# A change to a kernel

A Trainium2 kernel in Tile. Each change is traced through the code before it is run; then its result is given, and at the end why.

## The inputs

From the reference program:

~~~python
kernel_name = 'mk_seq_postln_d1_jaxref_r4_eec7fc'
_drawn_inputs = setup_inputs
def setup_inputs(seed: int=0):
    np.random.seed(seed)
    _w = jnp.asarray
    def _L0_attn_setup():
        import jax, jax.numpy as jnp
        import numpy as np
        B, T, C = (2, 512, 256)
        N_HEAD = 16
        HEAD_DIM = C // N_HEAD
        ATTN_MODE = 'local'
        LOCAL_ATTN_CTX = 64
        def build_mask(n, attn_mode, local_attn_ctx):
            i = jnp.arange(n)[:, None]
            j = jnp.arange(n)[None, :]
            causal = j <= i
            if attn_mode == 'all':
                return causal
            if attn_mode == 'local':
                return causal & (j >= i - local_attn_ctx)
            if attn_mode == 'strided':
                return causal & (j % local_attn_ctx == 0)
            raise ValueError(attn_mode)
        key = jax.random.key(seed)
        k1, k2, k3 = jax.random.split(key, 3)
        s = 0.02
        return {'x': jax.random.normal(k1, (B, T, C), dtype=jnp.float32), 'W_attn': jax.random.normal(k2, (C, 3 * C), dtype=jnp.float32) * s, 'b_attn': jnp.zeros((3 * C,), dtype=jnp.float32), 'W_proj': jax.random.normal(k3, (C, C), dtype=jnp.float32) * s, 'b_proj': jnp.zeros((C,), dtype=jnp.float32)}
    _L0_attn_in = _L0_attn_setup()
    def _L0_ffn_setup():
        import jax, jax.numpy as jnp
        import numpy as np
        LN_EPS = 1e-12
        key = jax.random.key(seed)
        ks = jax.random.split(key, 8)
        B, S, H, I, E = (4, 512, 256, 1024, 8)
        sH = 1.0 / np.sqrt(H)
        sI = 1.0 / np.sqrt(I)
        return {'hidden_states': jax.random.normal(ks[0], (B, S, H), dtype=jnp.float32), 'Wr': jax.random.uniform(ks[1], (E, H), jnp.float32, -sH, sH), 'W1': jax.random.uniform(ks[2], (E, H, I), jnp.float32, -sH, sH), 'b1': jax.random.uniform(ks[3], (E, I), jnp.float32, -sH, sH), 'Wo': jax.random.uniform(ks[4], (I, H), jnp.float32, -sI, sI), 'bo': jax.random.uniform(ks[5], (H,), jnp.float32, -sI, sI), 'gamma': jnp.ones((H,), jnp.float32), 'beta': jnp.zeros((H,), jnp.float32)}
    _L0_ffn_in = _L0_ffn_setup()
    _d = {'L0_attn_x': _L0_attn_in['x'], 'L0_attn_W_attn': _L0_attn_in['W_attn'], 'L0_attn_b_attn': _L0_attn_in['b_attn'], 'L0_attn_W_proj': _L0_attn_in['W_proj'], 'L0_attn_b_proj': _L0_attn_in['b_proj'], 'L0_ffn_Wr': _L0_ffn_in['Wr'], 'L0_ffn_W1': _L0_ffn_in['W1'], 'L0_ffn_b1': _L0_ffn_in['b1'], 'L0_ffn_Wo': _L0_ffn_in['Wo'], 'L0_ffn_bo': _L0_ffn_in['bo'], 'L0_ffn_gamma': _L0_ffn_in['gamma'], 'L0_ffn_beta': _L0_ffn_in['beta']}
    _x0 = _d['L0_attn_x']
    _d['L0_attn_x'] = jax.random.normal(jax.random.fold_in(jax.random.key(seed), 1), (2, 2048, 256), dtype=_x0.dtype)
    del _x0
    return _d
def setup_inputs(seed=0):
    import zlib
    import numpy as np
    out = dict(_drawn_inputs(seed))
    spreads = {'L0_attn_b_attn': (0.0, 0.1),
     'L0_attn_b_proj': (0.0, 0.1),
     'L0_ffn_gamma': (1.0, 0.2),
     'L0_ffn_beta': (0.0, 0.1)}
    factors = {'L0_attn_W_attn': 3.177, 'L0_ffn_b1': 8.0, 'L0_ffn_bo': 5.907}
    for name, (base, spread) in spreads.items():
        noise = np.random.default_rng([zlib.crc32(name.encode()), seed]).standard_normal(out[name].shape)
        drawn = base * np.exp(spread * noise) if base else spread * noise
        out[name] = jnp.asarray(drawn.astype(out[name].dtype))
    for name, factor in factors.items():
        out[name] = (out[name] * factor).astype(out[name].dtype)
    return out
~~~

## The kernel

This version passes the check below.

~~~python
from contextlib import ExitStack
import concourse.bass as bass
import concourse.tile as tile
from concourse import mybir
from concourse.bass import ds, ts
from concourse.masks import make_identity
from concourse._compat import with_exitstack
F32 = mybir.dt.float32
BF16 = mybir.dt.bfloat16
I32 = mybir.dt.int32
AF = mybir.ActivationFunctionType
ALU = mybir.AluOpType
AX = mybir.AxisListType
P = 128
CTX = 64
HD = 16
CH = 512
TPC = CH // P
NEG = -1.0e30
LN_EPS_BLOCK = 1e-5
LN_EPS_FFN = 1e-12
@with_exitstack
def kernel_body(
    ctx: ExitStack,
    tc: tile.TileContext,
    x: bass.AP,
    w_attn: bass.AP,
    b_attn: bass.AP,
    w_proj: bass.AP,
    b_proj: bass.AP,
    wr: bass.AP,
    w1: bass.AP,
    b1: bass.AP,
    wo: bass.AP,
    bo: bass.AP,
    gamma: bass.AP,
    beta: bass.AP,
    out: bass.AP,
):
    nc = tc.nc
    B, T, C = x.shape
    E, _, FF = w1.shape
    KC = C // P
    NH = C // HD
    NT = B * T // P
    TPB = T // P
    NF = FF // P
    NB = (B * T - E) // P + E
    GB = 3
    assert NB % GB == 0 and C == 256 and NH == 16
    xf = x.rearrange("b t c -> (b t) c")
    of = out.rearrange("b t c -> (b t) c")
    const = ctx.enter_context(tc.tile_pool(name="const", bufs=1))
    wpool = ctx.enter_context(tc.tile_pool(name="wpool", bufs=1))
    dram = ctx.enter_context(tc.tile_pool(name="dram", bufs=1, space=bass.MemoryType.DRAM))
    x1_d = dram.tile([B * T, C], F32, name="x1_d")
    ident = const.tile([P, P], F32, name="ident")
    make_identity(nc, ident)
    ident_b = const.tile([P, P], BF16, name="ident_b")
    nc.vector.tensor_copy(ident_b, ident)
    eps_block = const.tile([P, 1], F32, name="eps_block")
    nc.gpsimd.memset(eps_block, LN_EPS_BLOCK)
    eps_ffn = const.tile([P, 1], F32, name="eps_ffn")
    nc.gpsimd.memset(eps_ffn, LN_EPS_FFN)
    minus_half = const.tile([P, 1], F32, name="minus_half")
    nc.gpsimd.memset(minus_half, -0.5)
    logits = const.tile([P, NT, E], F32, name="logits")
    wrT = wpool.tile([P, KC, E], F32, name="wrT")
    def layernorm_scale(pool, mv, n, eps, name):
        sd = pool.tile([P, n], F32, tag="sd", name=f"sd_{name}")
        nc.scalar.activation(sd, mv[:, :, 1], AF.Sqrt, bias=eps, scale=1.0)
        rs = pool.tile([P, n], F32, tag="rs", name=f"rs_{name}")
        nc.vector.reciprocal(rs, sd)
        return rs
    with ExitStack() as att:
        aw = att.enter_context(tc.tile_pool(name="aw", bufs=1))
        xp = att.enter_context(tc.tile_pool(name="xp", bufs=2))
        p2 = att.enter_context(tc.tile_pool(name="p2", bufs=2))
        small = att.enter_context(tc.tile_pool(name="small", bufs=4))
        ps_s = att.enter_context(tc.tile_pool(name="ps_s", bufs=1, space=bass.MemoryType.PSUM))
        ps_t = att.enter_context(tc.tile_pool(name="ps_t", bufs=2, space=bass.MemoryType.PSUM))
        ps_m = att.enter_context(tc.tile_pool(name="ps_m", bufs=2, space=bass.MemoryType.PSUM))
        def psum(name):
            return ps_m.tile([P, 512], F32, tag="pm", name=name)
        def load_x(c):
            xt = xp.tile([P, TPC, C], F32, tag="xt", name=f"xt_{c}")
            nc.sync.dma_start(
                out=xt, in_=xf[ts(c, CH), :].rearrange("(j p) c -> p j c", p=P)
            )
            return xt
        xts = {0: load_x(0)}
        wa = aw.tile([P, KC, 3 * C], F32, name="wa")
        wav = w_attn.rearrange("(k p) f -> p k f", p=P)
        nc.sync.dma_start(out=wa[:, :, 0 : 2 * C], in_=wav[:, :, 0 : 2 * C])
        nc.sync.dma_start(out=wa[:, :, 2 * C : 3 * C], in_=wav[:, :, 2 * C : 3 * C])
        bst = aw.tile([3 * KC, P], F32, name="bst")
        nc.sync.dma_start(out=bst, in_=b_attn.rearrange("(g p) -> g p", p=P))
        wpj = aw.tile([P, KC, C], F32, name="wpj")
        nc.sync.dma_start(out=wpj, in_=w_proj.rearrange("(k p) f -> p k f", p=P))
        bv_bc = aw.tile([P, C], F32, name="bv_bc")
        nc.sync.dma_start(out=bv_bc, in_=b_attn[2 * C : 3 * C].partition_broadcast(P))
        bp_bc = aw.tile([P, C], F32, name="bp_bc")
        nc.sync.dma_start(out=bp_bc, in_=b_proj.partition_broadcast(P))
        wrs = aw.tile([E, C], F32, name="wrs")
        nc.sync.dma_start(out=wrs, in_=wr)
        bqkv = aw.tile([P, 3 * KC], F32, name="bqkv")
        pb = psum("pb")
        nc.tensor.transpose(pb[:, 0 : 3 * KC], bst, ident[0 : 3 * KC, 0 : 3 * KC])
        nc.vector.tensor_copy(bqkv, pb[:, 0 : 3 * KC])
        for k in range(KC):
            pw = psum(f"pw_{k}")
            nc.tensor.transpose(pw[:, 0:E], wrs[:, ts(k, P)], ident[0:E, 0:E])
            nc.vector.tensor_copy(wrT[:, k, :], pw[:, 0:E])
        par_i = aw.tile([P, 1], I32, name="par_i")
        nc.gpsimd.iota(par_i, pattern=[[0, 1]], base=0, channel_multiplier=1)
        nc.vector.tensor_scalar(par_i, par_i, HD, None, ALU.bitwise_and)
        par_f = aw.tile([P, 1], F32, name="par_f")
        nc.vector.tensor_copy(par_f, par_i)
        half = aw.tile([P, 2], F32, name="half")
        unit = HD**-0.5 / HD
        nc.vector.tensor_scalar(half[:, 0:1], par_f, -unit, HD**-0.5, ALU.mult, ALU.add)
        nc.vector.tensor_scalar(half[:, 1:2], par_f, unit, None, ALU.mult)
        bq1 = aw.tile([P, KC], F32, name="bq1")
        nc.vector.tensor_scalar(bq1, bqkv[:, 0:KC], half[:, 1:2], None, ALU.mult)
        low, high = slice(0, CTX), slice(CTX, P)
        row63 = aw.tile([P, 2], F32, name="row63")
        row_i = aw.tile([P, 1], I32, name="row_i")
        off_i = aw.tile([P, P], I32, name="off_i")
        lag_i = aw.tile([P, 2, CTX], I32, name="lag_i")
        for part in (low, high):
            nc.gpsimd.iota(row_i[part], pattern=[[0, 1]], base=0, channel_multiplier=1)
            nc.gpsimd.iota(off_i[part], pattern=[[1, P]], base=0, channel_multiplier=-1)
            nc.gpsimd.iota(lag_i[part], pattern=[[0, 2], [1, CTX]], base=0, channel_multiplier=-1)
        nc.vector.tensor_copy(row63[:, 0:1], row_i)
        nc.vector.tensor_scalar(row63[:, 0:1], row63[:, 0:1], CTX - 1.0, None, ALU.is_equal)
        nc.vector.tensor_scalar(row63[:, 1:2], row63[:, 0:1], -1.0, 1.0, ALU.mult, ALU.add)
        off = aw.tile([P, P], F32, name="off")
        nc.vector.tensor_copy(off, off_i)
        lag = aw.tile([P, P], F32, name="lag")
        nc.vector.tensor_copy(lag, lag_i.rearrange("p a q -> p (a q)"))
        nc.vector.tensor_scalar(lag, lag, 0.0, row63[:, 0:1], ALU.is_gt, ALU.max)
        m_a = aw.tile([P, P], BF16, name="m_a")
        nc.vector.tensor_scalar(m_a, lag, NEG, None, ALU.mult)
        one = aw.tile([P, P], F32, name="one")
        nc.vector.tensor_scalar(one, off, 0.0, row63[:, 1:2], ALU.is_equal, ALU.mult)
        two = aw.tile([P, P], F32, name="two")
        nc.vector.tensor_scalar(two, off, CTX + 1.0, None, ALU.is_equal)
        nc.vector.tensor_tensor(one, one, two, ALU.subtract)
        nc.vector.tensor_scalar(two, off, 1.5, row63[:, 0:1], ALU.is_gt, ALU.mult)
        nc.vector.tensor_tensor(one, one, two, ALU.add)
        m_b = aw.tile([P, 4, P], BF16, name="m_b")
        nc.vector.tensor_copy(m_b, one.unsqueeze(1).to_broadcast([P, 4, P]))
        m_b = m_b.rearrange("p h c -> p (h c)")
        late = aw.tile([P, P], F32, name="late")
        nc.vector.tensor_scalar(late, off, float(CTX), NEG, ALU.is_gt, ALU.mult)
        nc.vector.tensor_scalar(off, off, 0.0, NEG, ALU.is_lt, ALU.mult)
        nc.vector.tensor_tensor(off, off, late, ALU.add)
        nc.vector.memset(off[low, 0:CTX], NEG)
        m_first = aw.tile([P, 4, P], BF16, name="m_first")
        nc.vector.tensor_copy(m_first, off.unsqueeze(1).to_broadcast([P, 4, P]))
        m_first = m_first.rearrange("p h c -> p (h c)")
        qs, ks, vs, vh, xbs, xTs, x1s, x1Ts, pxs = {}, {}, {}, {}, {}, {}, {}, {}, {}
        banks, probs, maxes, sums, pTs, pas, rTs, avs = {}, {}, {}, {}, {}, {}, {}, {}
        def project(c, piece, part):
            pm = psum(f"pj_{c}_{piece}_{part}")
            if piece == 0:
                for j in range(TPC):
                    nc.tensor.transpose(pm[:, ts(j, P)], xts[c][:, j, ts(part, P)], ident)
            elif piece in (1, 2):
                f = (piece - 1) * KC + part
                for k in range(KC):
                    nc.tensor.matmul(
                        pm, lhsT=wa[:, k, ts(f, P)], rhs=xTs[c][:, k, :],
                        start=(k == 0), stop=(k == KC - 1),
                    )
            else:
                for a in range(2):
                    for k in range(KC):
                        nc.tensor.matmul(
                            pm[:, ts(a, C)],
                            lhsT=xTs[c][:, k, ts(2 * part + a, P)],
                            rhs=wa[:, k, 2 * C : 3 * C],
                            start=(k == 0), stop=(k == KC - 1),
                        )
            pxs[c, piece, part] = pm
        def prepare(c, piece):
            first = c % (TPB // TPC) == 0
            if piece == 0:
                if c + 1 < B * T // CH:
                    xts[c + 1] = load_x(c + 1)
                xTs[c] = p2.tile([P, KC, CH], F32, tag="xT", name=f"xT_{c}")
                xbs[c] = xp.tile([P, TPC, C], F32, tag="xb", name=f"xb_{c}")
            elif piece == 1:
                qs[c] = p2.tile([P, KC, 2, CH], F32, tag="q", name=f"q_{c}")
            elif piece == 2:
                ks[c] = p2.tile([P, KC, CTX + CH], F32, tag="k", name=f"k_{c}")
                if first:
                    nc.gpsimd.memset(ks[c][:, :, 0:CTX], 0.0)
                else:
                    nc.gpsimd.tensor_copy(ks[c][:, :, 0:CTX], ks[c - 1][:, :, CH : CH + CTX])
            else:
                vs[c] = p2.tile([P, TPC, NH // 2, 3, HD], F32, tag="v", name=f"v_{c}")
                nc.gpsimd.memset(vs[c][:, :, :, 1, :].rearrange("p j m d -> p (j m) d"), 0.0)
                vh[c] = p2.tile([P, TPC, NH // 2, 3, HD], F32, tag="h", name=f"h_{c}")
                if first:
                    nc.gpsimd.memset(vh[c][0:CTX, 0].rearrange("p m s d -> p (m s d)"), 0.0)
        def keep(c, piece, part):
            pm = pxs.pop((c, piece, part))
            if piece == 0:
                if part == 0:
                    nc.vector.tensor_copy(xTs[c][:, part, :], pm)
                else:
                    nc.scalar.copy(xTs[c][:, part, :], pm)
            elif piece == 1:
                nc.scalar.activation(
                    qs[c][:, part, 1, :], pm, AF.Identity,
                    bias=bq1[:, part : part + 1], scale=half[:, 1:2],
                )
                nc.vector.tensor_scalar(
                    qs[c][:, part, 0, :], pm, bqkv[:, part : part + 1], half[:, 0:1],
                    ALU.add, ALU.mult,
                )
            elif piece == 2:
                f = KC + part
                if part == 0:
                    nc.vector.tensor_scalar(
                        ks[c][:, part, CTX : CTX + CH], pm, bqkv[:, f : f + 1], None, ALU.add
                    )
                else:
                    nc.scalar.activation(
                        ks[c][:, part, CTX : CTX + CH], pm, AF.Identity,
                        bias=bqkv[:, f : f + 1], scale=1.0,
                    )
            else:
                for a in range(2):
                    nc.vector.tensor_tensor(
                        vs[c][:, 2 * part + a, :, 0::2, :],
                        pm[:, ts(a, C)].rearrange("p (m s d) -> p m s d", s=2, d=HD),
                        bv_bc.rearrange("p (m s d) -> p m s d", s=2, d=HD),
                        ALU.add,
                    )
                if part == 1:
                    v, h = vs[c], vh[c]
                    row = "p j m s d -> p j (m s d)"
                    if c % (TPB // TPC) > 0:
                        nc.sync.dma_start(
                            out=h[low, 0].rearrange("p m s d -> p (m s d)"),
                            in_=vs[c - 1][high, TPC - 1].rearrange("p m s d -> p (m s d)"),
                        )
                    nc.sync.dma_start(
                        out=h[low, 1:TPC].rearrange(row), in_=v[high, 0 : TPC - 1].rearrange(row)
                    )
                    nc.sync.dma_start(out=h[high].rearrange(row), in_=v[low].rearrange(row))
        def scores(i, pair):
            c, j = divmod(i, TPC)
            if pair == 0:
                banks[i] = {}
            for r in (2 * pair, 2 * pair + 1):
                sc = ps_s.tile([P, 4, P], F32, tag=f"s{r}", name=f"s_{i}_{r}")
                banks[i][r] = sc
                rows = (low, high)[r % 2]
                nc.tensor.matmul(
                    sc.rearrange("p h c -> p (h c)"),
                    lhsT=ident_b if i % TPB == 0 else m_a[rows],
                    rhs=m_first if i % TPB == 0 else m_b[rows],
                    start=True, stop=False,
                )
            for g in range(KC):
                for o in range(2):
                    for a in range(2):
                        for r in (2 * pair, 2 * pair + 1):
                            rows = slice(32 * r, 32 * r + 32)
                            t0 = j * P + a * CTX
                            nc.tensor.matmul(
                                banks[i][r][a * CTX : (a + 1) * CTX, 2 * g + o, :],
                                lhsT=qs[c][rows, g, o, t0 : t0 + CTX],
                                rhs=ks[c][rows, g, t0 : t0 + P],
                                start=False,
                                stop=(g == KC - 1 and o == 1),
                            )
        def row_max(i, r):
            if r == 0:
                probs[i] = p2.tile([P, 4, 4, P], F32, tag="pr", name=f"pr_{i}", bufs=3)
                maxes[i] = small.tile([P, 4, 4], F32, tag="nm", name=f"nm_{i}")
            nc.vector.tensor_reduce(maxes[i][:, r, :], banks[i][r], AX.X, ALU.max, negate=True)
        def exps(i, r):
            for x in range(4):
                nc.scalar.activation(
                    probs[i][:, r, x, :], banks[i][r][:, x, :], AF.Exp,
                    bias=maxes[i][:, r, x : x + 1], scale=1.0,
                )
        def fold(i, pair):
            pr = probs[i]
            if pair == 0:
                sums[i] = p2.tile([P, NH, P // 2], F32, tag="fd", name=f"fd_{i}")
            fd = sums[i]
            two = slice(2 * pair, 2 * pair + 2)
            nc.gpsimd.tensor_tensor(
                fd[:, 8 * pair : 8 * pair + 8, :],
                pr[:, two, :, 0:CTX].rearrange("p r x c -> p (r x) c"),
                pr[:, two, :, CTX:P].rearrange("p r x c -> p (r x) c"), ALU.add,
            )
            if pair == 1:
                n = P // 4
                while n >= 8:
                    nc.gpsimd.tensor_tensor(
                        fd[:, :, 0:n], fd[:, :, 0:n], fd[:, :, n : 2 * n], ALU.add
                    )
                    n //= 2
        def inverse(i):
            sm = small.tile([P, NH], F32, tag="sm", name=f"sm_{i}")
            nc.vector.tensor_reduce(sm, sums.pop(i)[:, :, 0:8], AX.X, ALU.add)
            ri = small.tile([P, NH], F32, tag="ri", name=f"ri_{i}")
            nc.vector.reciprocal(ri, sm)
            rw = p2.tile([P, KC, 4, 2, HD], F32, tag="rw", name=f"rw_{i}")
            nc.gpsimd.tensor_copy(
                rw.rearrange("p g r o d -> p r g o d"),
                ri.rearrange("p (r g o) -> p r g o", r=4, g=KC).unsqueeze(4).to_broadcast(
                    [P, 4, KC, 2, HD]
                ),
            )
            rTs[i] = rw
        def turn(i, r):
            if r == 0:
                pTs[i] = p2.tile([P, 4, 4, P], F32, tag="pT", name=f"pT_{i}")
            pt = ps_t.tile([P, 4, P], F32, tag="pt", name=f"pt_{i}_{r}")
            for x in range(4):
                nc.tensor.transpose(pt[:, x, :], probs[i][:, r, x, :], ident)
            if r == 0:
                nc.scalar.copy(pTs[i][:, r], pt)
            else:
                nc.vector.tensor_copy(pTs[i][:, r], pt)
        def weigh(i):
            c, j = divmod(i, TPC)
            pT = pTs.pop(i)
            pa = psum(f"pa_{i}")
            values = [t[c][:, j].rearrange("p m s d -> p m (s d)") for t in (vh, vs)]
            for g in range(KC):
                for a in range(2):
                    for o in range(2):
                        for r in range(4):
                            nc.tensor.matmul(
                                pa[32 * r : 32 * r + 32, g * P + a * CTX : g * P + (a + 1) * CTX],
                                lhsT=values[a][:, 4 * g + r, o * HD : o * HD + 32],
                                rhs=pT[:, r, 2 * g + o, a * CTX : (a + 1) * CTX],
                                start=(o == 0), stop=(o == 1),
                            )
            pas[i] = pa
        def turn_inverse(i):
            pt = ps_t.tile([P, 4, P], F32, tag="pt", name=f"pr1_{i}")
            rw = rTs.pop(i).rearrange("p g r o d -> p g (r o d)")
            for g in range(KC):
                nc.tensor.transpose(pt[:, g, :], rw[:, g, :], ident)
            rT = p2.tile([P, KC * P], F32, tag="rT", name=f"rT_{i}")
            nc.scalar.copy(rT, pt[:, 0:KC, :].rearrange("p g t -> p (g t)"))
            rTs[i] = rT
        def normalise(i):
            av = p2.tile([P, KC * P], F32, tag="av", name=f"av_{i}")
            nc.vector.tensor_tensor(av, pas.pop(i)[:, 0:C], rTs.pop(i), ALU.mult)
            avs[i] = av
        def join(i):
            c, j = divmod(i, TPC)
            av = avs.pop(i)
            py = psum(f"py_{i}")
            for k in range(KC):
                nc.tensor.matmul(
                    py[:, 0:C], lhsT=av[:, ts(k, P)], rhs=wpj[:, k, :],
                    start=(k == 0), stop=(k == KC - 1),
                )
            s = xbs[c][:, j, :]
            nc.vector.tensor_tensor(s, py[:, 0:C], s, ALU.add)
            st = small.tile([P, 6], F32, tag="st", name=f"st_{i}")
            mv = small.tile([P, 2], F32, tag="mv", name=f"mv_{i}")
            nc.vector.bn_stats(st, s)
            nc.vector.bn_aggr(mv, st)
            maxes[i] = mv
        def norm(i):
            c, j = divmod(i, TPC)
            mv = maxes.pop(i)
            rs = small.tile([P, 1], F32, tag="rs", name=f"rs_{i}")
            nc.gpsimd.tensor_tensor(rs, mv[:, 1:2], eps_block, ALU.add)
            nc.gpsimd.tensor_tensor(rs, rs, minus_half, ALU.pow)
            x1 = xp.tile([P, C], F32, tag="x1", name=f"x1_{i}", bufs=4)
            nc.gpsimd.tensor_scalar(
                x1, xbs[c][:, j, :], mv[:, 0:1], rs, ALU.subtract, ALU.mult
            )
            nc.sync.dma_start(out=x1_d[ts(i, P), :], in_=x1)
            x1s[i] = x1
        def turn_x1(i):
            c, j = divmod(i, TPC)
            if j == 0:
                x1Ts[c] = p2.tile([P, TPC, KC, P], F32, tag="x1T", name=f"x1T_{c}")
            pt = ps_t.tile([P, 4, P], F32, tag="pt", name=f"px1_{i}")
            x1 = x1s.pop(i)
            for k in range(KC):
                nc.tensor.transpose(pt[:, k, :], x1[:, ts(k, P)], ident)
            nc.scalar.copy(x1Ts[c][:, j], pt[:, 0:KC, :])
        def route(c):
            pl = psum(f"pl_{c}")
            for j in range(TPC):
                for k in range(KC):
                    nc.tensor.matmul(
                        pl[:, j * E : (j + 1) * E], lhsT=x1Ts[c][:, j, k, :], rhs=wrT[:, k, :],
                        start=(k == 0), stop=(k == KC - 1),
                    )
            nc.vector.tensor_copy(
                logits[:, c * TPC : (c + 1) * TPC, :].rearrange("p j e -> p (j e)"),
                pl[:, 0 : TPC * E],
            )
        ET = mybir.EngineType
        att.enter_context(
            tc.manual_schedule(engines={ET.PE, ET.DVE, ET.Activation, ET.Pool, ET.SP})
        )
        def add_bias(c):
            nc.gpsimd.tensor_tensor(
                xbs[c], xts[c], bp_bc.unsqueeze(1).to_broadcast([P, TPC, C]), ALU.add
            )
        for n in range(4):
            prepare(0, n)
            for part in range(2):
                project(0, n, part)
                keep(0, n, part)
        add_bias(0)
        for i in range(NT + 4):
            t = i if i < NT else None
            u = i - 1 if 0 <= i - 1 < NT else None
            c, piece = i // TPC + 1, i % TPC
            more = c < NT // TPC
            if more:
                prepare(c, piece)
            if u is not None:
                turn(u, 0)
                turn(u, 1)
            if t is not None:
                scores(t, 0)
                row_max(t, 0)
                exps(t, 0)
                row_max(t, 1)
                scores(t, 1)
            if u is not None:
                fold(u, 1)
                turn(u, 2)
                turn(u, 3)
            if t is not None:
                exps(t, 1)
                row_max(t, 2)
                row_max(t, 3)
            if more:
                project(c, piece, 0)
                keep(c, piece, 0)
            if t is not None:
                exps(t, 2)
            if u is not None:
                inverse(u)
                weigh(u)
                turn_inverse(u)
            if 0 <= i - 3 < NT:
                turn_x1(i - 3)
            if more:
                project(c, piece, 1)
            if u is not None:
                normalise(u)
            if t is not None:
                exps(t, 3)
            if more:
                keep(c, piece, 1)
            if u is not None:
                join(u)
            if 0 <= i - 2 < NT:
                norm(i - 2)
            if t is not None:
                fold(t, 0)
            if more and piece == 1:
                add_bias(c)
            if i >= 3 and (i - 3) % TPC == TPC - 1:
                route((i - 3) // TPC)
    ps_sc = ctx.enter_context(tc.tile_pool(name="ps_sc", bufs=2, space=bass.MemoryType.PSUM))
    ps_1 = ctx.enter_context(tc.tile_pool(name="ps_1", bufs=4, space=bass.MemoryType.PSUM))
    def psum(name):
        return ps_1.tile([P, 512], F32, tag="ps", name=name)
    def psum2(name):
        return ps_sc.tile([P, 2, 512], F32, tag="sc", name=name)
    fw = ctx.enter_context(tc.tile_pool(name="fw", bufs=1))
    b1_rows = fw.tile([E * NF, P], F32, name="b1_rows")
    nc.sync.dma_start(out=b1_rows, in_=b1.rearrange("e (f p) -> (e f) p", p=P))
    b1T = fw.tile([P, E, NF], F32, name="b1T")
    p_b1 = psum("p_b1")
    nc.tensor.transpose(p_b1[:, 0 : E * NF], b1_rows, ident[0 : E * NF, 0 : E * NF])
    nc.vector.tensor_copy(b1T.rearrange("p e f -> p (e f)"), p_b1[:, 0 : E * NF])
    wo_sb = fw.tile([P, NF, C], F32, name="wo_sb")
    nc.sync.dma_start(out=wo_sb, in_=wo.rearrange("(k p) f -> p k f", p=P))
    bo_bc = fw.tile([P, C], F32, name="bo_bc")
    nc.sync.dma_start(out=bo_bc, in_=bo.partition_broadcast(P))
    ga_bc = fw.tile([P, C], F32, name="ga_bc")
    nc.sync.dma_start(out=ga_bc, in_=gamma.partition_broadcast(P))
    be_bc = fw.tile([P, C], F32, name="be_bc")
    nc.sync.dma_start(out=be_bc, in_=beta.partition_broadcast(P))
    g_idx = fw.tile([P, NB], I32, name="g_idx")
    s_idx = fw.tile([P, NB], I32, name="s_idx")
    eid = fw.tile([P, NB], I32, name="eid")
    with tc.tile_pool(name="rt", bufs=1) as rt, tc.tile_pool(name="rt2", bufs=3) as rt2:
        def iota(shape, pattern, base, cm, name):
            ti = rt.tile(shape, I32, name=f"{name}_i")
            nc.gpsimd.iota(ti, pattern=pattern, base=base, channel_multiplier=cm)
            tf = rt.tile(shape, F32, name=f"{name}_f")
            nc.vector.tensor_copy(tf, ti)
            return tf
        e_rank = iota([P, E], [[-1, E]], E, 0, "e_rank")
        col = iota([P, P], [[1, P]], 0, 0, "col")
        tile128 = iota([P, NT], [[P, NT]], 0, 0, "tile128")
        tok1 = iota([P, NT], [[P, NT]], 1, 1, "tok1")
        before = rt.tile([P, P], BF16, name="before")
        nc.gpsimd.memset(before, 1.0)
        nc.gpsimd.affine_select(
            out=before, in_=before, pattern=[[1, P]], compare_op=ALU.is_gt,
            fill=0.0, base=0, channel_multiplier=-1,
        )
        ones = rt.tile([P, P], BF16, name="ones")
        nc.gpsimd.memset(ones, 1.0)
        go_on = rt.tile([P, E, NT], F32, name="go_on")
        nc.gpsimd.memset(go_on, 1.0)
        nc.gpsimd.memset(go_on[:, :, 0:1], 0.0)
        one_e = rt.tile([P, E], F32, name="one_e")
        nc.gpsimd.memset(one_e, 1.0)
        top = rt.tile([P, NT], F32, name="top")
        nc.vector.tensor_reduce(top, logits, AX.X, ALU.max)
        eq = rt.tile([P, NT, E], F32, name="eq")
        nc.vector.tensor_tensor(
            eq, logits, top.unsqueeze(2).to_broadcast([P, NT, E]), ALU.is_equal
        )
        nc.vector.tensor_tensor(
            eq, eq, e_rank.unsqueeze(1).to_broadcast([P, NT, E]), ALU.mult
        )
        nc.vector.tensor_reduce(top, eq, AX.X, ALU.max)
        oh = rt.tile([P, NT, E], BF16, name="oh")
        nc.vector.tensor_tensor(
            oh, eq, top.unsqueeze(2).to_broadcast([P, NT, E]), ALU.is_equal
        )
        ohf = oh.rearrange("p t e -> p (t e)")
        p_rank = psum("p_rank")
        nc.tensor.matmul(p_rank[:, 0 : NT * E], lhsT=before, rhs=ohf, start=True, stop=True)
        p_cnt = psum("p_cnt")
        nc.tensor.matmul(p_cnt[:, 0 : NT * E], lhsT=ones, rhs=ohf, start=True, stop=True)
        cnt = rt.tile([P, E, NT], F32, name="cnt")
        nc.vector.tensor_copy(cnt, p_cnt[:, 0 : NT * E].rearrange("p (t e) -> p e t", e=E))
        upto = rt.tile([P, E, NT], F32, name="upto")
        nc.vector.tensor_tensor_scan(
            upto.rearrange("p e t -> p (e t)"),
            go_on.rearrange("p e t -> p (e t)"),
            cnt.rearrange("p e t -> p (e t)"),
            0.0, ALU.mult, ALU.add,
        )
        more = rt.tile([P, E, NT], F32, name="more")
        nc.vector.tensor_tensor(
            more,
            upto[:, :, NT - 1 : NT].to_broadcast([P, E, NT]),
            tile128.unsqueeze(1).to_broadcast([P, E, NT]),
            ALU.is_gt,
        )
        nblk = rt.tile([P, E], F32, name="nblk")
        nc.vector.tensor_reduce(nblk, more, AX.X, ALU.add)
        bend = rt.tile([P, E], F32, name="bend")
        nc.vector.tensor_tensor_scan(bend, one_e, nblk, 0.0, ALU.mult, ALU.add)
        base = rt.tile([P, E], F32, name="base")
        nc.vector.tensor_tensor(base, bend, nblk, ALU.subtract)
        nc.vector.tensor_scalar(base, base, float(P), None, ALU.mult)
        nc.vector.tensor_tensor(upto, upto, cnt, ALU.subtract)
        nc.vector.tensor_tensor(
            upto, upto, base.unsqueeze(2).to_broadcast([P, E, NT]), ALU.add
        )
        place = rt.tile([P, NT, E], F32, name="place")
        nc.vector.tensor_tensor(
            place,
            p_rank[:, 0 : NT * E].rearrange("p (t e) -> p t e", e=E),
            upto.rearrange("p e t -> p t e"),
            ALU.add,
        )
        nc.vector.tensor_tensor(place, place, oh, ALU.mult)
        pos = rt.tile([P, NT], F32, name="pos")
        nc.vector.tensor_reduce(pos, place, AX.X, ALU.add)
        pos_i = rt.tile([P, NT], I32, name="pos_i")
        nc.vector.tensor_copy(pos_i, pos)
        lo_i = rt.tile([P, NT], I32, name="lo_i")
        nc.vector.tensor_scalar(lo_i, pos_i, P - 1, None, ALU.bitwise_and)
        hi_i = rt.tile([P, NT], I32, name="hi_i")
        nc.vector.tensor_scalar(hi_i, pos_i, 7, None, ALU.logical_shift_right)
        lo = rt.tile([P, NT], F32, name="lo")
        nc.vector.tensor_copy(lo, lo_i)
        hi = rt.tile([P, NT], F32, name="hi")
        nc.vector.tensor_copy(hi, hi_i)
        done = rt.tile([P, NB, E], F32, name="done")
        nc.vector.tensor_tensor(
            done,
            bend.unsqueeze(1).to_broadcast([P, NB, E]),
            col[:, 0:NB].unsqueeze(2).to_broadcast([P, NB, E]),
            ALU.is_le,
        )
        eidf = rt.tile([P, NB], F32, name="eidf")
        nc.vector.tensor_reduce(eidf, done, AX.X, ALU.add)
        nc.vector.tensor_scalar(eidf, eidf, float(E - 1), None, ALU.min)
        nc.vector.tensor_copy(eid, eidf)
        p_tok = psum("p_tok")
        for t in range(NT):
            row = rt2.tile([P, P], F32, tag="row", name=f"row_{t}")
            nc.vector.tensor_scalar(row, col, lo[:, t : t + 1], None, ALU.is_equal)
            blk = rt2.tile([P, NB], F32, tag="blk", name=f"blk_{t}")
            nc.vector.tensor_scalar(
                blk, col[:, 0:NB], hi[:, t : t + 1], tok1[:, t : t + 1],
                ALU.is_equal, ALU.mult,
            )
            nc.tensor.matmul(
                p_tok[:, 0:NB], lhsT=row, rhs=blk, start=(t == 0), stop=(t == NT - 1)
            )
        tokf = rt.tile([P, NB], F32, name="tokf")
        nc.vector.tensor_scalar(tokf, p_tok[:, 0:NB], -1.0, None, ALU.add)
        away = rt.tile([P, NB], F32, name="away")
        nc.vector.tensor_scalar(away, tokf, 0.0, float(2 * B * T), ALU.is_lt, ALU.mult)
        nc.vector.tensor_tensor(away, away, tokf, ALU.add)
        nc.vector.tensor_copy(s_idx, away)
        nc.vector.tensor_scalar(tokf, tokf, 0.0, None, ALU.max)
        nc.vector.tensor_copy(g_idx, tokf)
    f2 = ctx.enter_context(tc.tile_pool(name="f2", bufs=2))
    f3 = ctx.enter_context(tc.tile_pool(name="f3", bufs=3))
    f6 = ctx.enter_context(tc.tile_pool(name="f6", bufs=6))
    fs = ctx.enter_context(tc.tile_pool(name="fs", bufs=4))
    xgs, wbs, bcs, xTs, gTs, pys = {}, {}, {}, {}, {}, {}
    xbos, xbes = {}, {}
    def gather(b):
        xg = f6.tile([P, C], F32, tag="xg", name=f"xg_{b}")
        nc.gpsimd.indirect_dma_start(
            out=xg,
            out_offset=None,
            in_=x1_d[:, :],
            in_offset=bass.IndirectOffsetOnAxis(ap=g_idx[:, b : b + 1], axis=0),
        )
        xgs[b] = xg
    def load_weights(b):
        e_sp = nc.sync.value_load(eid[0:1, b : b + 1], min_val=0, max_val=E - 1)
        wb = f3.tile([P, KC, FF], F32, tag="wb", name=f"wb_{b}")
        nc.sync.dma_start(
            out=wb, in_=w1[ds(e_sp, 1), :, :].rearrange("e (k p) f -> p (e k) f", p=P)
        )
        wbs[b] = wb
    def load_bias(b):
        e_dve = nc.vector.value_load(eid[0:1, b : b + 1], min_val=0, max_val=E - 1)
        bc = fs.tile([P, NF], F32, tag="bc", name=f"bc_{b}")
        nc.vector.tensor_copy(bc, b1T[:, ds(e_dve, 1), :].rearrange("p e f -> p (e f)"))
        bcs[b] = bc
    def residuals(b):
        xbos[b] = fs.tile([P, C], F32, tag="xbo", name=f"xbo_{b}")
        nc.gpsimd.tensor_tensor(xbos[b], xgs[b], bo_bc, ALU.add)
        xbes[b] = fs.tile([P, C], F32, tag="xbe", name=f"xbe_{b}")
        nc.gpsimd.tensor_tensor(xbes[b], xgs[b], be_bc, ALU.add)
    def turn_in(b):
        px = psum(f"pg_{b}")
        for k in range(KC):
            nc.tensor.transpose(px[:, ts(k, P)], xgs[b][:, ts(k, P)], ident)
        xT = f3.tile([P, KC, P], F32, tag="xgT", name=f"xgT_{b}")
        xTs[b] = px, xT
    def keep_turned(b):
        px, xT = xTs[b]
        nc.vector.tensor_copy(xT.rearrange("p k t -> p (k t)"), px[:, 0:C])
    def first_layer(b, h):
        if h == 0:
            gTs[b] = psum2(f"ph_{b}"), f2.tile([P, NF, P], F32, tag="gT", name=f"gT_{b}")
        ph, _ = gTs[b]
        wb, xT = wbs[b], xTs[b][1]
        for f in range(h * NF // 2, (h + 1) * NF // 2):
            for k in range(KC):
                nc.tensor.matmul(
                    ph[:, h, ts(f % (NF // 2), P)],
                    lhsT=wb[:, k, ts(f, P)], rhs=xT[:, k, :],
                    start=(k == 0), stop=(k == KC - 1),
                )
    def gelus(b, h):
        ph, gT = gTs[b]
        for f in range(h * NF // 2, (h + 1) * NF // 2):
            nc.scalar.activation(
                gT[:, f, :], ph[:, h, ts(f % (NF // 2), P)], AF.Gelu,
                bias=bcs[b][:, f : f + 1], scale=1.0,
            )
    def second_layer(b):
        gT = gTs.pop(b)[1]
        py = psum(f"py2_{b}")
        for f in range(NF):
            nc.tensor.matmul(
                py[:, 0:C], lhsT=gT[:, f, :], rhs=wo_sb[:, f, :],
                start=(f == 0), stop=(f == NF - 1),
            )
        pys[b] = py
    def stats(v, eps, name):
        st = fs.tile([P, 6], F32, tag=f"st{name[0]}", name=f"st_{name}")
        mv = fs.tile([P, 2], F32, tag=f"mv{name[0]}", name=f"mv_{name}")
        nc.vector.bn_stats(st, v)
        nc.vector.bn_aggr(mv, st)
        rs = fs.tile([P, 1], F32, tag=f"rs{name[0]}", name=f"rs_{name}")
        nc.gpsimd.tensor_tensor(rs, mv[:, 1:2], eps, ALU.add)
        nc.gpsimd.tensor_tensor(rs, rs, minus_half, ALU.pow)
        return mv, rs
    def finish_block(b):
        y = f3.tile([P, C], F32, tag="y", name=f"y_{b}")
        nc.vector.tensor_tensor(y, pys.pop(b)[:, 0:C], xbos.pop(b), ALU.add)
        mv, rs = stats(y, eps_ffn, f"b{b}")
        yield
        nc.vector.scalar_tensor_tensor(y, y, mv[:, 0:1], ga_bc, ALU.subtract, ALU.mult)
        nc.vector.scalar_tensor_tensor(y, y, rs, xbes.pop(b), ALU.mult, ALU.add)
        yield
        mv, rs = stats(y, eps_block, f"c{b}")
        yield
        res = f3.tile([P, C], F32, tag="res", name=f"res_{b}")
        nc.vector.tensor_scalar(res, y, mv[:, 0:1], rs, ALU.subtract, ALU.mult)
        nc.gpsimd.indirect_dma_start(
            out=of[:, :],
            out_offset=bass.IndirectOffsetOnAxis(ap=s_idx[:, b : b + 1], axis=0),
            in_=res,
            in_offset=None,
            bounds_check=B * T - 1,
            oob_is_err=False,
        )
        yield
    ET = mybir.EngineType
    with tc.manual_schedule(engines={ET.PE, ET.DVE, ET.Activation, ET.Pool}):
        for b in range(3):
            load_weights(b)
            load_bias(b)
        for b in range(4):
            gather(b)
        for b in range(2):
            turn_in(b)
            keep_turned(b)
        residuals(0)
        for h in range(2):
            first_layer(0, h)
            gelus(0, h)
        for b in range(NB + 1):
            last = finish_block(b - 1) if b > 0 else iter(())
            if b + 4 < NB:
                gather(b + 4)
            next(last, None)
            if b + 1 < NB:
                first_layer(b + 1, 0)
                gelus(b + 1, 0)
                residuals(b + 1)
            next(last, None)
            if b + 3 < NB:
                load_weights(b + 3)
                load_bias(b + 3)
            next(last, None)
            if b + 1 < NB:
                first_layer(b + 1, 1)
                gelus(b + 1, 1)
            if b + 2 < NB:
                turn_in(b + 2)
                keep_turned(b + 2)
            next(last, None)
            if b < NB:
                second_layer(b)
_INS = [
    "L0_attn_x", "L0_attn_W_attn", "L0_attn_b_attn", "L0_attn_W_proj", "L0_attn_b_proj",
    "L0_ffn_Wr", "L0_ffn_W1", "L0_ffn_b1", "L0_ffn_Wo", "L0_ffn_bo", "L0_ffn_gamma", "L0_ffn_beta",
]
_OUTS = [((2, 2048, 256), "float32")]
def kernel(**inputs):
    import numpy as _np
    import concourse.bacc as _bacc
    import concourse.tile as _tile
    from concourse import mybir as _mybir
    from concourse.bass_utils import run_bass_kernel_spmd as _run
    nc = _bacc.Bacc("TRN2", target_bir_lowering=False, num_devices=1)
    arrays, args = {}, []
    for name in _INS:
        a = _np.ascontiguousarray(inputs[name])
        arrays[f"in_{name}_dram"] = a
        args.append(nc.dram_tensor(f"in_{name}_dram", a.shape, _mybir.dt.from_np(a.dtype), kind="ExternalInput").ap())
    for i, (shape, dtype) in enumerate(_OUTS):
        dt = _mybir.dt.from_np(_np.dtype(dtype))
        args.append(nc.dram_tensor(f"out_{i}_dram", shape, dt, kind="ExternalOutput").ap())
    with _tile.TileContext(nc) as tc:
        kernel_body(tc, *args)
    r = _run(nc, [arrays], core_ids=[0])
    got = tuple(r.results[0][f"out_{i}_dram"] for i in range(len(_OUTS)))
    return got[0]
~~~

## The check

Each version is built for the chip and then run in the instruction-level simulator with its race detector on. The run must end, and the outputs must be finite and agree with the reference within bounds. A version can fail by a data race, a semaphore race, a deadlock, NaN or inf, wrong values, a read of memory that it has not written, or a refusal by the build. The simulator fills memory that was never written with NaN and refuses most reads of bytes that still belong to an earlier tile. Tile gives a tile its slot at its first write; tiles of one tag take their slots in the order in which the code first writes them, while other ready work may be reordered; a deadlock over slots is found when the kernel is built.

## Change 1, to the kernel above

~~~diff
--- before.py
+++ after.py
@@ -160,7 +160,7 @@
         nc.vector.tensor_copy(m_first, off.unsqueeze(1).to_broadcast([P, 4, P]))
         m_first = m_first.rearrange("p h c -> p (h c)")
         qs, ks, vs, vh, xbs, xTs, x1s, x1Ts, pxs = {}, {}, {}, {}, {}, {}, {}, {}, {}
-        banks, probs, maxes, sums, pTs, pas, rTs, avs = {}, {}, {}, {}, {}, {}, {}, {}
+        pts, banks, probs, maxes, sums, pTs, pas, rTs, avs, norms = [{} for _ in range(10)]
         def project(c, piece, part):
             pm = psum(f"pj_{c}_{piece}_{part}")
             if piece == 0:
@@ -251,11 +251,10 @@
                         out=h[low, 1:TPC].rearrange(row), in_=v[high, 0 : TPC - 1].rearrange(row)
                     )
                     nc.sync.dma_start(out=h[high].rearrange(row), in_=v[low].rearrange(row))
-        def scores(i, pair):
+        def scores(i):
             c, j = divmod(i, TPC)
-            if pair == 0:
-                banks[i] = {}
-            for r in (2 * pair, 2 * pair + 1):
+            banks[i] = {}
+            for r in range(4):
                 sc = ps_s.tile([P, 4, P], F32, tag=f"s{r}", name=f"s_{i}_{r}")
                 banks[i][r] = sc
                 rows = (low, high)[r % 2]
@@ -267,9 +266,9 @@
                 )
             for g in range(KC):
                 for o in range(2):
-                    for a in range(2):
-                        for r in (2 * pair, 2 * pair + 1):
-                            rows = slice(32 * r, 32 * r + 32)
+                    for r in range(4):
+                        rows = slice(32 * r, 32 * r + 32)
+                        for a in range(2):
                             t0 = j * P + a * CTX
                             nc.tensor.matmul(
                                 banks[i][r][a * CTX : (a + 1) * CTX, 2 * g + o, :],
@@ -326,7 +325,10 @@
             pt = ps_t.tile([P, 4, P], F32, tag="pt", name=f"pt_{i}_{r}")
             for x in range(4):
                 nc.tensor.transpose(pt[:, x, :], probs[i][:, r, x, :], ident)
-            if r == 0:
+            pts[i, r] = pt
+        def keep_turned(i, r):
+            pt = pts.pop((i, r))
+            if r % 2 == 0:
                 nc.scalar.copy(pTs[i][:, r], pt)
             else:
                 nc.vector.tensor_copy(pTs[i][:, r], pt)
@@ -346,25 +348,25 @@
                                 start=(o == 0), stop=(o == 1),
                             )
             pas[i] = pa
+        def keep_weighed(i):
+            av = p2.tile([P, KC, P], F32, tag="av", name=f"av_{i}", bufs=3)
+            nc.scalar.copy(av.rearrange("p g t -> p (g t)"), pas.pop(i)[:, 0:C])
+            avs[i] = av
         def turn_inverse(i):
             pt = ps_t.tile([P, 4, P], F32, tag="pt", name=f"pr1_{i}")
             rw = rTs.pop(i).rearrange("p g r o d -> p g (r o d)")
             for g in range(KC):
                 nc.tensor.transpose(pt[:, g, :], rw[:, g, :], ident)
-            rT = p2.tile([P, KC * P], F32, tag="rT", name=f"rT_{i}")
-            nc.scalar.copy(rT, pt[:, 0:KC, :].rearrange("p g t -> p (g t)"))
-            rTs[i] = rT
+            rTs[i] = pt
         def normalise(i):
-            av = p2.tile([P, KC * P], F32, tag="av", name=f"av_{i}")
-            nc.vector.tensor_tensor(av, pas.pop(i)[:, 0:C], rTs.pop(i), ALU.mult)
-            avs[i] = av
+            nc.vector.tensor_tensor(avs[i], avs[i], rTs.pop(i)[:, 0:KC, :], ALU.mult)
         def join(i):
             c, j = divmod(i, TPC)
             av = avs.pop(i)
             py = psum(f"py_{i}")
             for k in range(KC):
                 nc.tensor.matmul(
-                    py[:, 0:C], lhsT=av[:, ts(k, P)], rhs=wpj[:, k, :],
+                    py[:, 0:C], lhsT=av[:, k, :], rhs=wpj[:, k, :],
                     start=(k == 0), stop=(k == KC - 1),
                 )
             s = xbs[c][:, j, :]
@@ -373,15 +375,18 @@
             mv = small.tile([P, 2], F32, tag="mv", name=f"mv_{i}")
             nc.vector.bn_stats(st, s)
             nc.vector.bn_aggr(mv, st)
-            maxes[i] = mv
-        def norm(i):
-            c, j = divmod(i, TPC)
-            mv = maxes.pop(i)
+            norms[i] = mv
+        def norm_scale(i):
+            mv = norms[i]
             rs = small.tile([P, 1], F32, tag="rs", name=f"rs_{i}")
             nc.gpsimd.tensor_tensor(rs, mv[:, 1:2], eps_block, ALU.add)
             nc.gpsimd.tensor_tensor(rs, rs, minus_half, ALU.pow)
+            norms[i] = mv, rs
+        def norm(i):
+            c, j = divmod(i, TPC)
+            mv, rs = norms.pop(i)
             x1 = xp.tile([P, C], F32, tag="x1", name=f"x1_{i}", bufs=4)
-            nc.gpsimd.tensor_scalar(
+            nc.vector.tensor_scalar(
                 x1, xbs[c][:, j, :], mv[:, 0:1], rs, ALU.subtract, ALU.mult
             )
             nc.sync.dma_start(out=x1_d[ts(i, P), :], in_=x1)
@@ -394,7 +399,10 @@
             x1 = x1s.pop(i)
             for k in range(KC):
                 nc.tensor.transpose(pt[:, k, :], x1[:, ts(k, P)], ident)
-            nc.scalar.copy(x1Ts[c][:, j], pt[:, 0:KC, :])
+            pts[i] = pt
+        def keep_x1(i):
+            c, j = divmod(i, TPC)
+            nc.scalar.copy(x1Ts[c][:, j], pts.pop(i)[:, 0:KC, :])
         def route(c):
             pl = psum(f"pl_{c}")
             for j in range(TPC):
@@ -422,64 +430,72 @@
                 keep(0, n, part)
         add_bias(0)
         for i in range(NT + 4):
-            t = i if i < NT else None
-            u = i - 1 if 0 <= i - 1 < NT else None
+            t, u, w, z = (n if 0 <= n < NT else None for n in range(i, i - 4, -1))
             c, piece = i // TPC + 1, i % TPC
             more = c < NT // TPC
             if more:
                 prepare(c, piece)
+            if w is not None:
+                inverse(w)
+            if t is not None:
+                scores(t)
+                row_max(t, 0)
             if u is not None:
                 turn(u, 0)
+                keep_turned(u, 0)
                 turn(u, 1)
             if t is not None:
-                scores(t, 0)
-                row_max(t, 0)
                 exps(t, 0)
                 row_max(t, 1)
-                scores(t, 1)
             if u is not None:
-                fold(u, 1)
-                turn(u, 2)
-                turn(u, 3)
+                keep_turned(u, 1)
+            if z is not None:
+                norm_scale(z)
+            if more:
+                project(c, piece, 0)
             if t is not None:
                 exps(t, 1)
                 row_max(t, 2)
                 row_max(t, 3)
+                fold(t, 0)
+            if u is not None:
+                turn(u, 2)
+                keep_turned(u, 2)
+                turn(u, 3)
+                keep_turned(u, 3)
             if more:
-                project(c, piece, 0)
                 keep(c, piece, 0)
+            if z is not None:
+                norm(z)
             if t is not None:
                 exps(t, 2)
-            if u is not None:
-                inverse(u)
-                weigh(u)
-                turn_inverse(u)
-            if 0 <= i - 3 < NT:
-                turn_x1(i - 3)
             if more:
                 project(c, piece, 1)
+            if w is not None:
+                turn_inverse(w)
+                normalise(w)
             if u is not None:
-                normalise(u)
+                weigh(u)
             if t is not None:
                 exps(t, 3)
+                fold(t, 1)
             if more:
                 keep(c, piece, 1)
             if u is not None:
-                join(u)
-            if 0 <= i - 2 < NT:
-                norm(i - 2)
-            if t is not None:
-                fold(t, 0)
-            if more and piece == 1:
+                keep_weighed(u)
+            if z is not None:
+                turn_x1(z)
+                keep_x1(z)
+            if w is not None:
+                join(w)
+            if more and piece == 2:
                 add_bias(c)
-            if i >= 3 and (i - 3) % TPC == TPC - 1:
-                route((i - 3) // TPC)
-    ps_sc = ctx.enter_context(tc.tile_pool(name="ps_sc", bufs=2, space=bass.MemoryType.PSUM))
+            if z is not None and z % TPC == TPC - 1:
+                route(z // TPC)
+    ps_h = ctx.enter_context(tc.tile_pool(name="ps_h", bufs=4, space=bass.MemoryType.PSUM))
     ps_1 = ctx.enter_context(tc.tile_pool(name="ps_1", bufs=4, space=bass.MemoryType.PSUM))
     def psum(name):
         return ps_1.tile([P, 512], F32, tag="ps", name=name)
-    def psum2(name):
-        return ps_sc.tile([P, 2, 512], F32, tag="sc", name=name)
     fw = ctx.enter_context(tc.tile_pool(name="fw", bufs=1))
     b1_rows = fw.tile([E * NF, P], F32, name="b1_rows")
     nc.sync.dma_start(out=b1_rows, in_=b1.rearrange("e (f p) -> (e f) p", p=P))
@@ -623,7 +639,7 @@
     f3 = ctx.enter_context(tc.tile_pool(name="f3", bufs=3))
     f6 = ctx.enter_context(tc.tile_pool(name="f6", bufs=6))
     fs = ctx.enter_context(tc.tile_pool(name="fs", bufs=4))
-    xgs, wbs, bcs, xTs, gTs, pys = {}, {}, {}, {}, {}, {}
+    xgs, wbs, bcs, xTs, gTs, phs, pys = {}, {}, {}, {}, {}, {}, {}
     xbos, xbes = {}, {}
     def gather(b):
         xg = f6.tile([P, C], F32, tag="xg", name=f"xg_{b}")
@@ -662,25 +678,26 @@
         nc.vector.tensor_copy(xT.rearrange("p k t -> p (k t)"), px[:, 0:C])
     def first_layer(b, h):
         if h == 0:
-            gTs[b] = psum2(f"ph_{b}"), f2.tile([P, NF, P], F32, tag="gT", name=f"gT_{b}")
-        ph, _ = gTs[b]
+            gTs[b] = f2.tile([P, NF, P], F32, tag="gT", name=f"gT_{b}")
+        ph = ps_h.tile([P, NF // 2, P], F32, tag="ph", name=f"ph_{b}_{h}")
+        phs[b, h] = ph
         wb, xT = wbs[b], xTs[b][1]
         for f in range(h * NF // 2, (h + 1) * NF // 2):
             for k in range(KC):
                 nc.tensor.matmul(
-                    ph[:, h, ts(f % (NF // 2), P)],
+                    ph[:, f % (NF // 2), :],
                     lhsT=wb[:, k, ts(f, P)], rhs=xT[:, k, :],
                     start=(k == 0), stop=(k == KC - 1),
                 )
     def gelus(b, h):
-        ph, gT = gTs[b]
+        ph, gT = phs.pop((b, h)), gTs[b]
         for f in range(h * NF // 2, (h + 1) * NF // 2):
             nc.scalar.activation(
-                gT[:, f, :], ph[:, h, ts(f % (NF // 2), P)], AF.Gelu,
+                gT[:, f, :], ph[:, f % (NF // 2), :], AF.Gelu,
                 bias=bcs[b][:, f : f + 1], scale=1.0,
             )
     def second_layer(b):
-        gT = gTs.pop(b)[1]
+        gT = gTs.pop(b)
         py = psum(f"py2_{b}")
         for f in range(NF):
             nc.tensor.matmul(
~~~

### Trace

1. The hunks, in order.
 - Dict line: ten dicts, adding `pts` and `norms`.
 - `scores(i)`: all four banks s0..s3 in one call; the `r` loop now sits outside `a`.
 - `turn` is split, with a new `keep_turned(i, r)`; tag "pt".
 - `keep_weighed`: new, tag "av" with bufs=3. Tag "rT" is gone, and `rTs[i]` becomes a PSUM tile. `normalise` works in place, and `join` indexes `av[:, k, :]`.
 - `norms` replaces the second use of `maxes`. `norm_scale` is split off, and the x1 `tensor_scalar` moves to VectorE.
 - `turn_x1` is split, with a new `keep_x1`.
 - Main loop: reordered into four stages t, u, w, z; `add_bias` moves to piece 2.
 - FFN: pool `ps_sc` (2 x 2 banks) becomes `ps_h` (4 x 1 bank), with dict `phs`.

2. Names. `[{} for _ in range(10)]` unpacks into pts, banks, probs, maxes, sums, pTs, pas, rTs, avs, norms: ten. `range(i, i - 4, -1)` gives four values. `pts` has keys `(i, r)` and `i`, a tuple and an int, so they cannot meet. `keep_turned` is defined again for the FFN in the same function scope; does the attention loop call the wrong one? The rebinding executes after the attention `with` block has finished, so the two-argument version is in force there. No remaining use of `psum2` or `ps_sc` is printed.

3. Loop ends. NT = 32. At i=0 only t is live; at i=1 u=0; at i=2 w=0; at i=3 z=0. Then i=34 gives z=31, where `z % TPC == TPC - 1` runs `route(7)`, and i=35 has all None. Every logits column is written.

4. Engines are in manual order, so a slot deadlock needs a first write placed before the last access of the tile that it replaces. Tag "pm", two slots, PE order at i=5: pj0, pj1, pa, py. `pa` replaces pj0, read by `keep(c, piece, 0)`, which stands before `weigh(u)`. `py` replaces pj1, read by `keep(c, piece, 1)`, before `join(w)`. With `route` at i=6, `pl` replaces pa, read by `keep_weighed(u)`, before it. At i=7 pj0 replaces py_4 and pj1 replaces pl, both read in trip 6. At i=30 only pa, py and sometimes pl remain, and the same order holds. No backward edge.

5. Tag "pt", two slots: turn0 (A), turn1 (B), turn2 (A), turn3 (B), pr1 (A), px1 (B). turn2 needs `keep_turned(u, 0)`, written right after turn0. turn3 needs `keep_turned(u, 1)`, after `row_max(t, 1)` but before turn2. pr1 needs `keep_turned(u, 2)` and px1 needs `keep_turned(u, 3)`, both already written. The next turn0 needs `normalise(w)`, and the next turn1 needs `keep_x1(z)`, both in the previous trip. On partial trips, each reader still stands before the second following writer. Could VectorE sit behind something that PE reaches later? `keep_turned(u, 1)` follows `row_max(t, 0..1)`, which need `scores(t)`, earlier on PE. Closed.

6. Score banks, one slot per tag. `scores(t)` now writes all four early. s_i_3 replaces s_{i-1}_3, last read by `exps(t, 3)` of trip i-1. PE merely waits on ScalarE work that needs no later PE instruction: `exps(t, 3)` is behind `keep(c, piece, 0)` and the turn copies, whose inputs are earlier PE work.

7. Order within a score bank. For each r the `start=True, stop=False` mask matmul covers all 128 partitions and 512 columns, then every score matmul has `start=False`, so each adds on set bits. The swap of `r` and `a` changes no accumulation group. The PSUM page of the Trainium skill warns that TensorE writes from different row tiles may not hit one bank together. Mask r=1 uses rows 64-127 and its scores rows 32-63. Formerly one matmul (r0, a0) stood between them; now mask2, mask3 and two r=0 matmuls do. For r=2 the gap grows from one matmul to five. The two `a` matmuls of one r share the row tile and differ in column tile and partitions, which that page allows. So any exposure there shrinks rather than grows.

8. `fd`, two slots: `fold(t, 0)` at i writes fd_i over fd_{i-2}. Its reader `inverse(w)` with w = i-2 runs at the head of trip i. `fold(t, 0)` stands after `exps(t, 1)`, so r=0,1 are written; `fold(t, 1)` stands after `exps(t, 3)`. `pr`, three slots: pr_i replaces pr_{i-3}, last read by `turn` at trip i-2.

9. `xb`, two slots, is the tight one. The first write is `add_bias(c)`. At i=6 it writes xbs[2] over xbs[0]. Who reads xbs[0] last? Token tile 3: `join(w)` at i=5 and `norm(z)` at i=6, printed earlier in that trip than `add_bias`. With piece 1 (i=5) the slot would have been needed too early; the diff says `piece == 2`. Is xbs[1] ready for join of tile 4? It is written at i=2 and used at i=6. At the end, xbs[7] is written at i=26 and first joined at i=30.

10. `xt`, two slots: at i=4 `load_x(3)` replaces xts[1], last read by `add_bias(1)` at i=2. At i=0 `load_x(2)` replaces xts[0], read before the loop.

11. Later consumers of q, k, v: `weigh(u)` of tile 3 at i=4 reads vs[0] and vh[0], overwritten only by vs[2] and vh[2] at i=7. ks[2] at i=6 replaces ks[0], last scored at i=3. The h DMAs issue at i=3 and vh[1] is first read at i=5, with Tile's dependencies between them.

12. New operands. `keep_weighed` copies 256 PSUM columns by ScalarE into a [P, 256] view of av. `normalise` is a VectorE op with one SBUF and one PSUM input, both [P, 2, 128]; the PSUM page allows at most one PSUM tensor. pr1 columns 0:KC are filled by two transposes just before. av_{i-1}, written at trip i, replaces av_{i-4}, joined at trip i-2. `norm` reads mv and rs as fp32 [P, 1] scalars, legal on VectorE. mv_z is written by `join` one trip earlier, with four slots; `norm_scale` on GpSimd touches SBUF only.

13. `rTs[w]` is rw from `inverse(w)`, popped by `turn_inverse(w)`, then holds pt, popped by `normalise(w)` next. `maxes[i]` is no longer overwritten. x1 is written by `norm(z)` before `turn_x1(z)` in the same trip; x1T is written by `keep_x1` before `route`.

14. FFN PSUM: ps_h 4 banks + ps_1 4 = 8. `ph` is 4 x 128 fp32 = 2 KiB. `first_layer` stores `phs[b, h]`, and `gelus` pops it right after. Groups per f finish before the next start, so a cleared bit harms no open group. `gTs[b]` is now the tile itself, and `second_layer` takes it whole. SBUF: rT frees 2 KiB and av adds 1 KiB.

15. Weighing: no slot cycle, unwritten read or illegal operand was found. The riskiest new access is `add_bias` writing xbs[c] over xbs[c-2], closed by `if more and piece == 2:` standing after `norm(z)`. The leftover doubt is row-tile timing in the score banks, which became looser. The forecast is a pass.

Verdict before the run: it passes the check (chance of passing: 91 in 100).

### Result

The version passed the check. It also gave the right result on a Trainium2 chip.

## Why change 1 passed

A near version deadlocked:

~~~text
DeadlockException: Deadlock detected!
Tile xb_2_791 (needed by I-1127, InstTensorTensor from kernel.py::423) is waiting for a slot of tag 'xb' of pool 'xp' (bufs=2); all of that tag's slots are held by xb_0_176, xb_1_234.
If the tiles on a line above must be live at the same time, raise bufs= for their tag or give some of them another tag.
  line 795, in kernel: with _tile.TileContext(nc) as tc:
~~~

From that version to this one:

~~~diff
--- before.py
+++ after.py
@@ -489,5 +489,5 @@
             if w is not None:
                 join(w)
-            if more and piece == 1:
+            if more and piece == 2:
                 add_bias(c)
             if z is not None and z % TPC == TPC - 1:
~~~

Likeliest place to break: tag "xb", two slots. `xbs[c]` is first written by `add_bias(c)` on GpSimd, so it needs the slot of `xbs[c - 2]`. In this version `norm(z)`, with z = i-3, is that tile's last reader, a trip later than `norm(i - 2)` before. For c=2 the readers of xb_0 end with `norm(3)` at i=6. `if more and piece == 2:` puts `add_bias(2)` at i=6, printed after `norm(z)`, so the slot can be freed.

The near version ran it at piece 1, i=5. The message says xb_2 waits for a slot while xb_0 and xb_1 hold both. It names the waiting InstTensorTensor, which by the code is the add in `add_bias`, the first write of a tile of tag "xb". It does not name the rest of the cycle, which the code gives: the Pool order is fixed by `manual_schedule`, `norm_scale(3)` is a later Pool instruction, and `norm(3)` needs its `rs`. The add waits for `norm(3)`, which waits for work behind the add.

In the earlier passing kernel piece 1 was safe because `norm(i - 2)` handled tile 3 at i=5, ahead of `add_bias`. The deciding rule, that a first write waits for a free slot while its engine's printed order holds, comes from the code and the message.

The trace in hindsight. The forecast was right, and step 9 decided it: it found `norm(z)` of tile 3 at i=6 as the last reader of xbs[0] and said that with piece 1 "the slot would have been needed too early". It did not spell out that `norm_scale(3)` would sit behind the add on Pool, which is what turns a wait into a cycle.



Step 7 left the row-tile timing in the score banks open. The chip run gave the right result, so no harm showed there in that run.

To carry over. When a pipeline stage moves to a later trip under a manual schedule, recompute the last reader of each slot it uses, and check that the next first write of that tag stands after that reader and after whatever feeds it on the writer's own engine.
